# A change to a kernel

A Trainium2 kernel in raw Bass. Each change is traced through the code before it is run; then its result is given, and at the end why.

## The inputs

From the reference program:

~~~python
kernel_name = 'mk_audio_tower_d1_tok_audfeat1024_r4_1b0c00'
~~~

The reference program's inputs, by name, type and shape:

~~~text
x: float32 [16, 375, 256]
L0_tok_W: float32 [256, 768]
L0_tok_b: float32 [256]
L0_attn_Wi: float32 [768, 256]
L0_attn_conv_w: float32 [384, 1, 4]
L0_attn_conv_b: float32 [384]
L0_attn_Wg: float32 [768, 384]
L0_attn_bg: float32 [768]
L0_attn_forget_base: float32 [384]
L0_attn_Wo: float32 [256, 384]
L0_ffn_w1: float32 [1024, 256]
L0_ffn_b1: float32 [1024]
L0_ffn_w2: float32 [256, 1024]
L0_ffn_b2: float32 [256]
~~~

## The kernel

This version passes the check below. Parts that the changes do not touch are left out, as marked.

~~~python
from contextlib import ExitStack
import concourse.bass as bass
from concourse import mybir
ALU = mybir.AluOpType
ACT = mybir.ActivationFunctionType
F32 = mybir.dt.float32
F32R = mybir.dt.float32r
P = 128
NSEQ = 16
T_IN = 375
DIM = 256
SHIFTS = (0, 3, 6)
T = T_IN - SHIFTS[-1]
# ... lines 14 to 16 left out
NT = T // TT
KX = DIM // P
HID = 384
KH = HID // P
FF = 1024
KF = FF // P
# ... lines 23 to 25 left out
NTOK = 3
NJ = len(SHIFTS) * KX
# ... lines 28 to 32 left out
LN_EPS = 1e-5
BETA_EPS = 1e-6
GATE_C = -8.0
# ... lines 36 to 42 stand in the diff
BANK_T2 = (2, 3)
BANK_TOK = (7, 0, 1)
BANK_TOK_SECOND = (2, 3, 4)
BANK_E_FIRST = (5, 6, 4, 2, 3, 1, 5, 6)
BANK_E = (2, 3, 1, 5, 6, 4, 2, 3)
# ... lines 48 to 54 stand in the diff
BANK_E_LAST = (5, 6, 1, 2, 3, 4, 5, 6)
BANK_FFN_LAST = {-2: (2, 3, 4), -1: (7, 0, 1)}
BANK_U = (7, 0, 1)
# ... lines 58 to 61 left out
def need(eng, sem, value):
    if isinstance(value, int) and value <= 0:
        return
    eng.wait_ge(sem, value)
# ... lines 66 to 69 left out
def tok_banks(n):
    return BANK_TOK_SECOND if at(n, 1) else BANK_TOK
def e_banks(n):
# ... lines 73 to 79 stand in the diff
        def sem(name):
            return ctx.enter_context(nc.semaphore(name))
        ps = ctx.enter_context(nc.psum_tensor("ps", [P, 8, 512], F32))
        gw_h, gw_l = sb("gw_h", [P, 5, KX, DIM], F32R), sb("gw_l", [P, 5, KX, DIM], F32R)
        wi_h, wi_l = sb("wi_h", [P, KX, 2 * HID], F32R), sb("wi_l", [P, KX, 2 * HID], F32R)
        wg_h, wg_l = sb("wg_h", [P, KH, 2 * HID], F32R), sb("wg_l", [P, KH, 2 * HID], F32R)
        wo_h, wo_l = sb("wo_h", [P, KH, DIM], F32R), sb("wo_l", [P, KH, DIM], F32R)
        w1_sign = sb("w1_sign", [P, KX, FF], F32R)
        w2_sign = sb("w2_sign", [P, KF, DIM], F32R)
        par = sb("par", [P, S_COLS])
        row = sb("row", [P, 2, DIM])
        alpha1 = sb("alpha1", [P, KF])
        alpha2 = sb("alpha2", [P, DIM])
# ... lines 93 to 96 left out
        ones = sb("ones", [P, P])
        mhalf = sb("mhalf", [P, NT])
        ln_bias = sb("ln_bias", [P, 1])
        x_raw = sb("x_raw", [P, 2, KX, T_IN])
        v = sb("v", [P, 5, KX, TT])
        v_h, v_l = sb("v_h", [P, 5, KX, TT], F32R), sb("v_l", [P, 5, KX, TT], F32R)
        x_h, x_l = (a[:, :, :, :].rearrange("p j k t -> p (j k t)")[:, 0:KX * T_IN].rearrange("p (a b) -> p a b", a=KX)
                    for a in (v_h, v_l))
        h = sb("h", [P, NH, NT, DIM])
        sums = sb("sums", [P, 3, NT, DIM])
        outb, ffn_s = sums[:, 0:2], sums[:, 2]
        flat_sums = sums[:, :, :, :].rearrange("p s t d -> p (s t d)")
        stage_a = flat_sums[:, 0:KX * FF]
        xn = sb("xn", [P, NT, DIM])
        stats = [sb(f"stats{j}", [P, NT, 6]) for j in (0, 1)]
        moment = [sb(f"moment{j}", [P, NT, 5]) for j in (0, 1)]
        mean = [sb(f"mean{j}", [P, NT]) for j in (0, 1)]
        var_eps = [sb(f"var_eps{j}", [P, NT]) for j in (0, 1)]
        rstd = [sb(f"rstd{j}", [P, NT]) for j in (0, 1)]
# ... lines 116 to 122 stand in the diff
        beta = sb("beta", [P, KH, T])
        state = sb("state", [P, KH, T])
        flat_beta = beta[:, :, :].rearrange("p a b -> p (a b)")
        stage_o = flat_beta[:, 0:KH * DIM]
        flat_decay, flat_gate = (a[:, :, :, :].rearrange("p s a b -> p (s a b)") for a in (decay, gate))
        tok_r0, tok_r1, tok_r2, tok_dif = (flat_decay[:, k * KX * DIM:(k + 1) * KX * DIM] for k in range(NT + 1))
        tok_sum, tok_mix = (flat_gate[:, a:a + KX * DIM] for a in (KH * T, KH * T + KX * DIM))
        g = sb("g", [P, KF, T])
        stage_c, stage_b = (g[:, :, :].rearrange("p a b -> p (a b)")[:, 0:k] for k in (KH * 2 * HID, KF * DIM))
        g_h, g_l = sb("g_h", [P, KF, T], F32R), sb("g_l", [P, KF, T], F32R)
        flat_gh, flat_gl = (a[:, :, :].rearrange("p a b -> p (a b)") for a in (g_h, g_l))
        tok_wh, tok_wl = (a[:, 0:NJ * DIM].rearrange("p (j o) -> p j o", j=NJ) for a in (flat_gh, flat_gl))
        x1_h, x1_l = (a[:, NJ * DIM:NJ * DIM + KX * T_IN].rearrange("p (a b) -> p a b", a=KX)
                      for a in (flat_gh, flat_gl))
        y0_h, y0_l = (a[:, NJ * DIM:NJ * DIM + KH * T] for a in (flat_gh, flat_gl))
        u15_h, u15_l = (a[:, :, :, :].rearrange("p j k d -> p (j k d)")[:, 0:KH * TP].rearrange("p (a b) -> p a b", a=KH)
                        for a in (gw_h, gw_l))
        flat_uh, flat_ul = (a[:, :, :].rearrange("p a b -> p (a b)")[:, 0:KH * T] for a in (u_h, u_l))
        tok_raw = flat_decay[:, 0:NJ * DIM].rearrange("p (j o) -> p j o", j=NJ)
# ... lines 142 to 148 stand in the diff
        w_hi, w_lo, wi_lo, wg_lo = sem("w_hi"), sem("w_lo"), sem("wi_lo"), sem("wg_lo")
        sp_step, sp_exp = sem("sp_step"), sem("sp_exp")
# ... lines 151 to 157 stand in the diff
        tok_done, h_ready = sem("tok_done"), sem("h_ready")
        bn_ready = [sem("bn_ready1"), sem("bn_ready2")]
        sums_ready, terms_ready = [sem("sums1"), sem("sums2")], [sem("terms1"), sem("terms2")]
        veps_ready, rstd_ready = [sem("veps1"), sem("veps2")], [sem("rstd1"), sem("rstd2")]
        xn1_ready, t1_done, xa_hi, xa_lo = sem("xn1_ready"), sem("t1_done"), sem("xa_hi"), sem("xa_lo")
        gi_done = sem("gi_done")
        tap0_ready, taps, u_hi, u_lo = sem("tap0_ready"), sem("taps"), sem("u_hi"), sem("u_lo")
        gate_ready = sem("gate_ready")
        fg_done, tanh_ready = sem("fg_done"), sem("tanh_ready")
        decay_ready, sq_ready, ln_ready, beta_ready = (
            sem("decay_ready"), sem("sq_ready"), sem("ln_ready"), sem("beta_ready"))
        v_ready, xt_ready, scanned, y_ready, y_hi, y_lo = (
            sem("v_ready"), sem("xt_ready"), sem("scanned"), sem("y_ready"), sem("y_hi"), sem("y_lo"))
        att_done, h2_ready = sem("att_done"), sem("h2_ready")
        xn2_ready, t2_done, xb_hi, xb_lo = sem("xn2_ready"), sem("t2_done"), sem("xb_hi"), sem("xb_lo")
        ff1_done, g_ready, g_hi, g_lo = sem("ff1_done"), sem("g_ready"), sem("g_hi"), sem("g_lo")
        ffn_done, ffn_scaled, outb_ready, out_ready = (
            sem("ffn_done"), sem("ffn_scaled"), sem("outb_ready"), sem("out_ready"))
        def raw(a):
            return a.bitcast(F32)
# ... lines 178 to 205 left out
        def state_by_tile(a, b):
            flat = state[:, :, :].rearrange("p a b -> p (a b)")
# ... lines 208 to 222 left out
        def _(sp_eng):
            def load(n, p):
                need(sp_eng, x_split, n - 1)
                sp_eng.dma_start(x_raw[:, p], xT[n]).then_inc(in_x[p], 16)
            def store(n, p):
                need(sp_eng, out_ready, n + 1)
                sp_eng.dma_start(out[n], outb[0:TT, p]).then_inc(out_stored[p], 16)
            def store_tiles(n, p):
                for t in range(NT):
                    sp_eng.wait_ge(out_ready, n + 1 + t)
                    sp_eng.dma_start(out[n][:, t], outb[0:TT, p, t]).then_inc(out_stored[p], 16)
            load(0, 0)
            for k in range(NTOK):
                cols = slice(k * NJ // NTOK * DIM, (k + 1) * NJ // NTOK * DIM)
                sp_eng.dma_start(flat_decay[:, cols], wtokT[:, cols]).then_inc(in_tok[k], 16)
            load(1, 1)
            sp_eng.dma_start(row[:, :, :], rows.partition_broadcast(P)).then_inc(in_row, 16)
            sp_eng.dma_start(stage_i, wiT).then_inc(in_wi, 16)
# ... lines 241 to 250 stand in the diff
                if exists(i - 1):
                    store(i - 1, 1 - p)
            steps(body)
            store_tiles(NSEQ - 1, (NSEQ - 1) % 2)
            sp_eng.wait_ge(out_stored[0], 16 * (NSEQ // 2))
            sp_eng.wait_ge(out_stored[1], 16 * (NSEQ // 2 - 1 + NT))
        @block.gpsimd
        def _(pool):
            pool.memset(ident[:, :], 0.0).then_inc(ident_zero, 1)
            pool.memset(ones[:, :], 1.0).then_inc(consts_ready, 1)
            pool.memset(mhalf[:, :], -0.5).then_inc(consts_ready, 1)
            pool.memset(ln_bias[:, :], 0.25 * (1.0 + BETA_EPS)).then_inc(consts_ready, 1)
            for padded in (xa_h, xa_l, xb_h, xb_l):
                pool.memset(raw(padded[:, :, T:TP]), 0.0).then_inc(pads_ready, 1)
# ... lines 265 to 268 left out
            def split_x(n, p):
                pool.wait_ge(x_hi, n + 1)
                hi, lo = (x1_h, x1_l) if at(n, 1) else (x_h[:, :, :], x_l[:, :, :])
                pool.tensor_tensor(lo, x_raw[:, p], raw(hi), ALU.subtract).then_inc(x_split, 1)
            def x_differences(n, p):
                pool.wait_ge(in_x[p], 8 * (n - p) + 16)
                pool.wait_ge(x_split, n)
# ... lines 276 to 278 left out
                pool.tensor_tensor(v[:, 1], delays(x, 3), delays(x, 1), ALU.subtract).then_inc(x_diff, 1)
                pool.tensor_tensor(v[:, 2], delays(x, 4), delays(x, 2), ALU.subtract).then_inc(x_diff, 1)
                pool.tensor_tensor(v[:, 0], delays(x, 2), delays(x, 0), ALU.subtract).then_inc(x_diff, 1)
            def x_differences_late(n, p):
                x = x_raw[:, p]
                pool.tensor_tensor(v[:, 3], delays(x, 2), delays(x, 1), ALU.subtract).then_inc(x_diff, 1)
                pool.tensor_tensor(v[:, 4], delays(x, 3), delays(x, 2), ALU.subtract).then_inc(x_diff, 1)
            def terms_low(n):
                pool.wait_ge(x_hi, n + 1)
                pool.tensor_tensor(v_l[:, :, :, :].rearrange("p j k t -> p (j k t)"),
                                   v[:, :, :, :].rearrange("p j k t -> p (j k t)"),
                                   raw(v_h[:, :, :, :]).rearrange("p j k t -> p (j k t)"),
                                   ALU.subtract).then_inc(x_split, 1)
            def rsqrt(n, which, tiles=slice(0, NT)):
                pool.wait_ge(veps_ready[which], norm_step(n, which, tiles))
                pool.tensor_tensor(rstd[which][0:TT, tiles], var_eps[which][0:TT, tiles], mhalf[0:TT, tiles],
                                   ALU.pow).then_inc(rstd_ready[which], 1)
# ... lines 296 to 308 left out
            def body(i, p):
# ... lines 310 to 314 left out
                elif exists(i + 1) and not at(i, 0):
                    if at(i, NSEQ - 2):
                        pool.wait_ge(tok_done, tok_before(NSEQ))
                        for padded in (u15_h, u15_l):
                            pool.memset(raw(padded[:, :, T:TP]), 0.0).then_inc(pads_ready, 1)
# ... lines 320 to 328 left out
            def finish(n, p):
                pool.wait_ge(outb_ready, n + 1)
                pool.wait_ge(ffn_scaled, n + 1)
# ... lines 332 to 365 stand in the diff
            x_differences_late(3, 1)
            pool.wait_ge(in_row, 16)
            steps(body)
        @block.scalar
        def _(act):
            act.dma_start(par[:, :], params).then_inc(in_par, 16)
            act.wait_ge(sp_step, 2)
            act.activation(sp[:, 2], sp[:, 1], ACT.Exp, scale=-1.0).then_inc(sp_exp, 1)
            def hi_part(dst, src, arrived):
                act.wait_ge(arrived, 16)
                act.activation(dst, src, ACT.Copy).then_inc(w_hi, 1)
            def signs(sign, staged, arrived):
                act.wait_ge(arrived, 16)
                act.activation(sign[:, :, :].rearrange("p a b -> p (a b)"), staged[:, :], ACT.Sign).then_inc(
                    signs_ready, 1)
            def magnitudes(k, staged):
                act.wait_ge(signs_ready, k)
                act.activation(staged[:, :], staged[:, :], ACT.Abs).then_inc(abs_ready, 1)
            def x_part(n, p):
# ... lines 385 to 388 left out
                act.activation(dst, x_raw[:, p], ACT.Copy).then_inc(x_hi, 1)
            def terms_high(n):
                act.wait_ge(x_terms, 3 * (n - DIRECT) + 3)
                act.wait_ge(tok_done, tok_before(n))
                act.activation(v_h[:, :, :, :].rearrange("p j k t -> p (j k t)"),
                               v[:, :, :, :].rearrange("p j k t -> p (j k t)"), ACT.Copy).then_inc(x_hi, 1)
            def outer_weights(tap_scale, j):
                tap, scale = tap_scale
                cols = slice(tap * KX * DIM, (tap + 1) * KX * DIM)
                for dst, whole in ((gw_h, flat_gh), (gw_l, flat_gl)):
                    act.activation(dst[:, j].rearrange("p k d -> p (k d)"), raw(whole[:, cols]), ACT.Copy,
# ... lines 400 to 406 left out
                                   scale=scale).then_inc(gw_hi, 1)
            x_part(0, 0)
            for k in range(NTOK):
# ... lines 410 to 419 stand in the diff
                    act.wait_ge(t1_done, 2 * n + c + 1)
                    if c == 0:
                        need(act, gi_done, 6 * n)
                    act.activation(by_time(xa_h[:, c, 0:T]), by_tile(ps[:, banks[c], 0:T]), ACT.Copy).then_inc(xa_hi, 1)
# ... lines 424 to 429 stand in the diff
                    act.activation(uc[:, n % 2, c], ps[:, BANK_U[c], 0:T], ACT.Identity,
                                   scale=par[:, S_CONVW + TAPS * c + 3:S_CONVW + TAPS * c + 4],
                                   bias=par[:, S_CONVB + c:S_CONVB + c + 1]).then_inc(tap0_ready, 1)
            def gate_gelu(n, p, chunks=GATE_ORDER):
                act.wait_ge(gi_done, 6 * n + 2 * KH)
                need(act, y_ready, y_before(n - 1))
                for c in chunks:
                    act.activation(gate[:, p, c], ps[:, BANK_GATE[c], 0:T], ACT.Gelu).then_inc(gate_ready, 1)
            def u_parts(n, chunks=range(KH)):
# ... lines 439 to 443 left out
                for c in chunks:
                    act.wait_ge(taps, 9 * n + 3 * (c + 1) if at(n, 0) or at(n, 1) or at(n, NSEQ - 1) else 9 * n + 6 + c + 1)
                    act.activation(u_terms(n)[0][:, c, 0:T], uc[:, n % 2, c], ACT.Copy).then_inc(u_hi, 1)
# ... lines 447 to 456 left out
            def xb_parts(n, banks=BANK_T2):
                for c in range(KX):
# ... lines 459 to 461 left out
                    act.activation(xb_h[:, c, 0:T], ps[:, banks[c], 0:T], ACT.Copy).then_inc(xb_hi, 1)
            def decays(n):
# ... lines 464 to 472 left out
                else:
                    act.wait_ge(decay_ready, 3 * n + 3)
                    need(act, xt_ready, n)
                    if at(n, 0):
                        act.wait_ge(w_lo, NTOK + 1)
# ... lines 478 to 506 left out
                    if k == 0:
                        need(act, att_done, 3 * n)
                    act.activation(y_by_tile(gated_parts(n)[0], a, b), state_by_tile(a, b), ACT.Copy).then_inc(y_hi, 1)
# ... lines 510 to 523 stand in the diff
                xa_parts(1, BANK_T1_SECOND)
                gates_tanh(0, [KH])
                magnitudes(2, stage_b)
                last_tap(1)
# ... lines 528 to 532 left out
                act.wait_ge(sp_step, SP_STEPS)
# ... lines 534 to 554 left out
            def body(i, p):
# ... lines 556 to 559 left out
                if at(i, 1):
# ... lines 561 to 565 left out
                    act.wait_ge(w_lo, NTOK + 1)
                    act.wait_ge(alpha_ready, 1)
# ... lines 568 to 604 left out
        def _(dve):
# ... lines 606 to 610 left out
            dve.wait_ge(in_par, 16)
# ... lines 612 to 619 left out
            def softplus_begin():
                sp_op(dve.memset(sp[:, 5], 0.0))
                dve.wait_ge(sp_exp, 1)
                sp_op(dve.tensor_scalar(sp[:, 3], sp[:, 2], 2.0, None, ALU.add))
                sp_op(dve.reciprocal(sp[:, 4], sp[:, 3]))
                sp_op(dve.tensor_tensor(sp[:, 2], sp[:, 2], sp[:, 4], ALU.mult))
                sp_op(dve.tensor_tensor(sp[:, 3], sp[:, 2], sp[:, 2], ALU.mult))
                for k in range(SP_TERMS, SP_SPLIT, -1):
                    series(k)
            def softplus_end():
                for k in range(SP_SPLIT, 0, -1):
                    series(k)
                sp_op(dve.scalar_tensor_tensor(out=sp[:, 4], in0=sp[:, 4], scalar=1.0, in1=sp[:, 2],
                                               op0=ALU.add, op1=ALU.mult))
                sp_op(dve.tensor_scalar(sp[:, 0], base, 0.0, 0.5 * GATE_C, ALU.max, ALU.mult))
                sp_op(dve.scalar_tensor_tensor(out=decay_c[:, :], in0=sp[:, 4], scalar=GATE_C, in1=sp[:, 0],
                                               op0=ALU.mult, op1=ALU.add))
                assert step[0] == SP_STEPS
            def lo_part(k, dst, src, hi):
                dve.wait_ge(w_hi, k)
# ... lines 640 to 646 stand in the diff
            def add_tok(n, p, tiles=range(NT)):
                for t in tiles:
                    dve.wait_ge(tok_done, 3 * n + t + 1)
                    if t == 0:
                        need(dve, outb_ready, n - NH + 1)
                    dve.tensor_tensor(h[0:TT, n % NH, t], ps[0:TT, tok_banks(n)[t], 0:DIM], row[0:TT, 0],
                                      ALU.add).then_inc(h_ready, 1)
                    dve.wait_ge(h_ready, 3 * n + t + 1)
                    dve.bn_stats(stats[0][0:TT, t], h[0:TT, n % NH, t]).then_inc(bn_ready[0], 1)
            def tok_outputs(n, stage):
                hn, pst = h[0:TT, n % NH], [ps[0:TT, b] for b in tok_banks(n)]
                done, had = tok_before(n), 3 * DIRECT + 8 * (n - DIRECT)
                m1, m2, m4 = pst[0][:, 0:DIM], pst[0][:, DIM:2 * DIM], pst[2][:, 0:DIM]
                m3, m0 = pst[1][:, 0:DIM], pst[1][:, DIM:2 * DIM]
# ... lines 661 to 665 left out
                if stage == 0:
# ... lines 667 to 669 left out
                    dve.tensor_tensor(hn[:, 1], hn[:, 0], m2, ALU.subtract).then_inc(h_ready, 1)
                    dve.tensor_tensor(hn[:, 2], hn[:, 0], m2, ALU.add).then_inc(h_ready, 1)
                    dve.wait_ge(tok_done, done + 4)
                    dve.wait_ge(h_ready, had + 3)
                    out(4, 1, dve.scalar_tensor_tensor(out=hn[:, 1], in0=m3, scalar=2.0, in1=hn[:, 1],
                                                       op0=ALU.mult, op1=ALU.add))
                    out(5, None, dve.tensor_tensor(hn[:, 0], m0, hn[:, 2], ALU.add))
                    out(6, 0, dve.tensor_tensor(hn[:, 0], m3, hn[:, 0], ALU.add))
                else:
                    dve.wait_ge(tok_done, done + 5)
                    out(7, None, dve.tensor_tensor(hn[:, 2], m4, hn[:, 2], ALU.add))
                    out(8, 2, dve.scalar_tensor_tensor(out=hn[:, 2], in0=m3, scalar=4.0, in1=hn[:, 2],
                                                       op0=ALU.mult, op1=ALU.add))
            def x_combine(n, p):
                k = n - DIRECT
                dve.wait_ge(x_diff, 5 * k + 5)
                dve.scalar_tensor_tensor(out=v[:, 0:3:2], in0=v[:, 0:2], scalar=-2.0, in1=v[:, 1:3],
                                         op0=ALU.mult, op1=ALU.add).then_inc(x_terms, 1)
                dve.scalar_tensor_tensor(out=v[:, 3], in0=v[:, 3], scalar=-2.0, in1=v[:, 4],
                                         op0=ALU.mult, op1=ALU.add).then_inc(x_terms, 1)
# ... lines 690 to 699 stand in the diff
                dve.scalar_tensor_tensor(out=tok_mix, in0=tok_r2, scalar=4.0, in1=tok_mix,
                                         op0=ALU.mult, op1=ALU.add).then_inc(tok_mixed, 1)
            def mix_differences():
                dve.wait_ge(tok_mixed, 3)
                dve.scalar_tensor_tensor(out=tok_dif, in0=tok_r1, scalar=-2.0, in1=tok_sum,
                                         op0=ALU.mult, op1=ALU.add).then_inc(tok_mixed, 1)
            def mixed_low(ks):
                for k in ks:
# ... lines 708 to 710 left out
                    dve.scalar_tensor_tensor(out=gw_l[:, j].rearrange("p k d -> p (k d)"), in0=src, scalar=scale,
                                             in1=raw(gw_h[:, j]).rearrange("p k d -> p (k d)"),
                                             op0=ALU.mult, op1=ALU.subtract).then_inc(gw_lo, 1)
            def moments(n, which, tiles=slice(0, NT)):
                st, mo = stats[which][0:TT, tiles], moment[which][0:TT, tiles]
                k = norm_step(n, which, tiles)
                dve.wait_ge(bn_ready[which], 3 * n + tiles.stop)
                dve.tensor_tensor(mo[:, :, 0:2], st[:, :, 1:3], st[:, :, 4:6], ALU.add).then_inc(sums_ready[which], 1)
                dve.tensor_tensor(mo[:, :, 2], st[:, :, 1], st[:, :, 4], ALU.subtract).then_inc(sums_ready[which], 1)
                dve.wait_ge(sums_ready[which], 2 * k)
                dve.tensor_scalar(mo[:, :, 3], mo[:, :, 1], 1.0 / DIM, LN_EPS, ALU.mult,
                                  ALU.add).then_inc(terms_ready[which], 1)
                dve.scalar_tensor_tensor(out=mo[:, :, 4], in0=mo[:, :, 2], scalar=0.25, in1=mo[:, :, 2],
                                         op0=ALU.mult, op1=ALU.mult).then_inc(terms_ready[which], 1)
                dve.tensor_scalar(mean[which][0:TT, tiles], mo[:, :, 0], 0.5, None, ALU.mult).then_inc(
                    terms_ready[which], 1)
                dve.wait_ge(terms_ready[which], 3 * k)
                dve.tensor_tensor(var_eps[which][0:TT, tiles], mo[:, :, 3], mo[:, :, 4], ALU.add).then_inc(
                    veps_ready[which], 1)
            def norm(n, p, which, xn, ready, transposed, tiles=slice(0, NT)):
                dve.wait_ge(rstd_ready[which], norm_step(n, which, tiles))
                need(dve, transposed, 2 * n)
                for t in range(NT)[tiles]:
                    dve.tensor_scalar(xn[0:TT, t], h[0:TT, n % NH, t], mean[which][0:TT, t:t + 1],
                                      rstd[which][0:TT, t:t + 1], ALU.subtract, ALU.mult).then_inc(ready, 1)
            def xa_low(n, banks):
                for c in range(KX):
                    dve.wait_ge(xa_hi, 2 * n + c + 1)
                    dve.tensor_tensor(by_time(xa_l[:, c, 0:T]), by_tile(ps[:, banks[c], 0:T]),
                                      by_time(raw(xa_h[:, c, 0:T])), ALU.subtract).then_inc(xa_lo, 1)
# ... lines 741 to 748 left out
            def tap(n, c, d):
                w = S_CONVW + TAPS * c + 3 - d
                dve.scalar_tensor_tensor(out=uc[:, n % 2, c, d:T], in0=ps[:, BANK_U[c], 0:T - d],
                                         scalar=par[:, w:w + 1], in1=uc[:, n % 2, c, d:T],
                                         op0=ALU.mult, op1=ALU.add).then_inc(taps, 1)
# ... lines 754 to 759 stand in the diff
                            dve.wait_ge(tap0_ready, 3 * n + c + 1)
                        else:
                            dve.wait_ge(taps, 9 * n + 3 * c + d - 1)
                        tap(n, c, d)
                u_low(n, [1, 2])
            def u_low(n, chunks=range(KH)):
                for c in chunks:
                    dve.wait_ge(u_hi, 3 * n + c + 1)
                    uh, ul = u_terms(n)
                    dve.tensor_tensor(ul[:, c, 0:T], uc[:, n % 2, c], raw(uh[:, c, 0:T]), ALU.subtract).then_inc(u_lo, 1)
            def input_term(n):
                dve.wait_ge(tanh_ready, 6 * n + 6)
                dve.scalar_tensor_tensor(out=state[:, :, :], in0=state[:, :, :], scalar=1.0, in1=uc[:, n % 2],
                                         op0=ALU.add, op1=ALU.mult).then_inc(v_ready, 1)
            def xb_low(n, banks=BANK_T2):
                for c in range(KX):
                    dve.wait_ge(xb_hi, 2 * n + c + 1)
                    dve.tensor_tensor(xb_l[:, c, 0:T], ps[:, banks[c], 0:T], raw(xb_h[:, c, 0:T]),
                                      ALU.subtract).then_inc(xb_lo, 1)
# ... lines 779 to 785 left out
            def recur(n, chunks=range(KH)):
                dve.wait_ge(xt_ready, n + 1)
                for c in chunks:
                    dve.tensor_tensor_scan(state[:, c], decay[:, n % 2, c], state[:, c], 0.0, ALU.mult,
                                           ALU.add).then_inc(scanned, 1)
            def gated(n, p, k=0):
# ... lines 792 to 795 left out
                dve.tensor_tensor(state[:, a:b], state[:, a:b], gate[:, p, a:b], ALU.mult).then_inc(y_ready, 1)
            def y_low(n, k=0):
# ... lines 798 to 800 left out
                dve.tensor_tensor(y_by_tile(yl, a, b), state_by_tile(a, b), y_by_tile(raw(yh), a, b),
                                  ALU.subtract).then_inc(y_lo, 1)
            def ffn_low(n, half):
# ... lines 804 to 810 left out
                dve.tensor_tensor(g_l[:, a:b], g[:, a:b], raw(g_h[:, a:b]), ALU.subtract).then_inc(g_lo, 1)
            def add_att(n, p):
                banks = BANK_ATT_LAST if at(n, NSEQ - 1) else BANK_ATT
                for t in range(NT):
                    dve.wait_ge(att_done, 3 * n + t + 1)
                    dve.tensor_tensor(h[0:TT, n % NH, t], h[0:TT, n % NH, t], ps[0:TT, banks[t], 0:DIM],
                                      ALU.add).then_inc(h2_ready, 1)
# ... lines 818 to 820 left out
                moments(n, 1)
            def scale_ffn(n):
                dve.wait_ge(ffn_done, n + 1)
                need(dve, out_ready, n)
                for t in range(NT):
# ... lines 826 to 851 stand in the diff
                mixed_low((2,))
                x_combine(3, 1)
                scale_input(0)
                recur(0, range(0, 2))
                gated(0, 0, 0)
                recur(0, range(2, KH))
                gated(0, 0, 1)
# ... lines 859 to 868 stand in the diff
                for c in range(KH):
                    dve.wait_ge(decay_ready, 3 * n + c + 1)
                    ins = dve.tensor_tensor(beta[:, c], decay[:, n % 2, c], decay[:, n % 2, c], ALU.mult)
# ... lines 872 to 874 left out
                def input_chunk(c):
                    dve.wait_ge(tanh_ready, 6 * n + KH + c + 1)
                    dve.scalar_tensor_tensor(out=state[:, c], in0=state[:, c], scalar=1.0, in1=uc[:, n % 2, c],
                                             op0=ALU.add, op1=ALU.mult).then_inc(v_ready, 1)
                def scale_chunk(c):
# ... lines 880 to 882 left out
                    dve.tensor_tensor(state[:, c], state[:, c], beta[:, c], ALU.mult).then_inc(xt_ready, 1)
                def scan_chunk(c):
                    dve.wait_ge(xt_ready, n + 1 + c)
                    dve.tensor_tensor_scan(state[:, c], decay[:, n % 2, c], state[:, c], 0.0, ALU.mult,
                                           ALU.add).then_inc(scanned, 1)
                def gated_chunk(c):
# ... lines 889 to 891 left out
                    dve.tensor_tensor(state[:, c], state[:, c], gate[:, p, c], ALU.mult).then_inc(y_ready, 1)
                def low_chunk(c):
                    dve.wait_ge(y_hi, y_before(n) + 1 + c)
                    dve.tensor_tensor(y_chunk_by_tile(flat_ul, c), state_chunk_by_tile(c),
                                      y_chunk_by_tile(raw(flat_uh), c), ALU.subtract).then_inc(y_lo, 1)
# ... lines 897 to 993 left out
            for t in range(NT):
                dve.wait_ge(ffn_done, n + 1 + t)
                dve.tensor_tensor(ffn_s[0:TT, t], ffn_tile(n, t), alpha2[0:TT, :],
                                  ALU.mult).then_inc(ffn_scaled, 1)
                dve.wait_ge(ffn_scaled, n + 1 + t)
                dve.tensor_tensor(outb[0:TT, p, t], outb[0:TT, p, t], ffn_s[0:TT, t], ALU.add).then_inc(out_ready, 1)
        @block.tensor
        def _(pe):
# ... lines 1002 to 1005 left out
            def busy(bank, n):
                for _ in range(n):
                    pe.matmul(ps[:, bank, 0:P], ones[:, :], ones[:, :], start=True, stop=True)
            def A_first():
                def add(t, j, which):
# ... lines 1011 to 1017 stand in the diff
                            add(t, j, which)
                pe.wait_ge(x_hi, 1)
# ... lines 1020 to 1036 stand in the diff
                    pe.wait_ge(gw_hi, 7)
                    pe.wait_ge(gw_lo, 3)
                for m, j in enumerate(Y_TERMS):
                    bank, half = tok_banks(n)[(0, 0, 1, 1, 2)[m]], (0, 1, 0, 1, 0)[m]
                    if half == 0:
                        pe.wait_ge(tanh_ready, 6 * (n - 1) + (1, 0, 2, 0, 3)[m])
                    for k in range(KX):
                        vh, vl, gh, gl = v_h[:, j, k], v_l[:, j, k], gw_h[:, j, k], gw_l[:, j, k]
                        ins = split_product(ps[0:TT, bank, half * DIM:(half + 1) * DIM],
                                            [(vh, gh), (vh, gl), (vl, gh)], k == 0, k == KX - 1)
                    ins.then_inc(tok_done, 1)
            def A(n, tiles=range(NT)):
                if at(n, 0):
                    return A_first()
                pe.wait_ge(x_split, n + 1)
# ... lines 1052 to 1054 left out
                for t in tiles:
                    if not at(n, 1):
                        need(pe, tanh_ready, 6 * (n - 1) + t + (3 if at(n, 2) else 1))
                    for j in range(NJ):
                        xh, xl = (delayed(x, j % KX, t + j // KX) for x in xs)
                        ins = split_product(ps[0:TT, tok_banks(n)[t], 0:DIM],
                                            [(xh, tok_wh[:, j]), (xh, tok_wl[:, j]), (xl, tok_wh[:, j])],
                                            j == 0, j == NJ - 1)
                    ins.then_inc(tok_done, 1)
            def transposes(n, xn, ready, banks, done):
                for t in range(NT):
                    pe.wait_ge(ready, 3 * n + t + 1)
                    for c in range(KX):
                        ins = pe.transpose(ps[:, banks[c], t * TT:(t + 1) * TT], xn[0:TT, t, c * P:(c + 1) * P],
                                           ident[0:TT, 0:TT])
                        if t == NT - 1:
                            ins.then_inc(done, 1)
            def B(n, prev, ms=range(2 * KH)):
                for m in ms:
# ... lines 1074 to 1079 stand in the diff
                        pe.wait_ge(tanh_ready, m + 2 if m else KH)
                    bank = BANK_U[m] if m < KH else BANK_GATE[m - KH]
                    f0 = HID + m * P if m < KH else (m - KH) * P
                    for k in range(KX):
                        wh, wl = wi_h[:, k, f0:f0 + P], wi_l[:, k, f0:f0 + P]
                        if m == 0:
                            pe.wait_ge(xa_lo, 2 * n + k + 1)
                        ins = split_product(ps[:, bank, 0:TP], [(wh, xa_h[:, k]), (wl, xa_h[:, k]), (wh, xa_l[:, k])],
                                            k == 0, k == KX - 1)
                    ins.then_inc(gi_done, 1)
            def gate_part(n, m, k):
                wh, wl = wg_h[:, k, m * P:(m + 1) * P], wg_l[:, k, m * P:(m + 1) * P]
                uh, ul = u_terms(n)
                return split_product(ps[:, fg_banks(n)[m], 0:TP], [(wh, uh[:, k]), (wl, uh[:, k]), (wh, ul[:, k])],
# ... lines 1094 to 1200 left out
            def F(n):
# ... lines 1202 to 1207 left out
                split_product(ffn_tile(n, 1), ffn_pairs(1, 0, KF)).then_inc(ffn_done, 1)
# ... lines 1209 to 1244 left out
            busy(BANK_FFN, WARM_UP)
            A(0)
            A(1, (0, 1))
# ... lines 1248 to 1254 stand in the diff
            pe.wait_ge(pads_ready, 6)
            def body(i, p):
                if at(i, 0):
# ... lines 1258 to 1282 left out
                    F_low(i - 1, 3)
                    return
                C_forget(i)
# ... lines 1286 to 1298 stand in the diff
                    D(0, -1)
                    A(2, (1, 2))
                    pe.wait_ge(alpha_ready, 2)
# ... lines 1302 to 1322 left out
def chunked(a, k):
    import numpy as np
    return np.ascontiguousarray(a.reshape(k, P, a.shape[1]).transpose(1, 0, 2).reshape(P, k * a.shape[1]))
def kernel(x, L0_tok_W, L0_tok_b, L0_attn_Wi, L0_attn_conv_w, L0_attn_conv_b, L0_attn_Wg, L0_attn_bg,
           L0_attn_forget_base, L0_attn_Wo, L0_ffn_w1, L0_ffn_b1, L0_ffn_w2, L0_ffn_b2):
    import numpy as np
    import concourse.bacc as bacc
    from concourse.bass_utils import run_bass_kernel_spmd
    def cols(v):
        return np.asarray(v).reshape(-1, P).T
    conv_w = np.asarray(L0_attn_conv_w).reshape(KH, P, TAPS).transpose(1, 0, 2).reshape(P, KH * TAPS)
    order = [t for k in range(NT) for t in range(T_IN) if t // NR % NT == k]
    arrays = {
        "xT": np.ascontiguousarray(np.asarray(x).reshape(NSEQ, T_IN, KX, P).transpose(0, 3, 2, 1)[..., order]),
        "wtokT": chunked(np.asarray(L0_tok_W).T, NJ),
        "wiT": chunked(np.asarray(L0_attn_Wi).T, KX),
# ... lines 1339 to 1344 stand in the diff
        "rows": np.ascontiguousarray(np.stack([np.asarray(L0_tok_b), np.asarray(L0_ffn_b2)])),
    }
    nc = bacc.Bacc("TRN2", target_bir_lowering=False, num_devices=1)
    args = [nc.dram_tensor(name, a.shape, F32, kind="ExternalInput").ap() for name, a in arrays.items()]
    out = nc.dram_tensor("out", (NSEQ, TT, NT, DIM), F32, kind="ExternalOutput").ap()
    tower(nc, *args, out)
    r = run_bass_kernel_spmd(nc, [arrays], core_ids=[0])
    rows_first = np.asarray(r.results[0]["out"]).reshape(NSEQ, NQ, NR, NT, DIM)
    return np.ascontiguousarray(rows_first.transpose(0, 1, 3, 2, 4)).reshape(NSEQ, T, DIM)
~~~

## The check

Each version is built for the chip and then run in the instruction-level simulator with its race detector on. The run must end, and the outputs must be finite and agree with the reference within bounds. A version can fail by a data race, a semaphore race, a deadlock, NaN or inf, wrong values, a read of memory that it has not written, or a refusal by the build. The simulator fills memory that was never written with NaN and refuses most reads of bytes that still belong to an earlier tile. The race detector takes semaphore waits and drains, with what follows from them, as order. Queue order serves between TensorE's matmuls and transposes, except in the row-tile case below; on another engine it does not order a compute instruction's write after an earlier compute instruction's read, whatever the distance. It also counts as data races, when nothing orders them, two engines on one PSUM bank and 32-partition quadrant, reads included; two matmuls from different row tiles of one tiling mode into one bank and quadrant; and two Pool instructions in which different Q7 cores both read or both write the same 16 partitions, the cores being counted from each operand's start partition. A wait on an engine's compute instruction covers its earlier compute instructions. Most reads of SBUF or PSUM bytes last written under another tensor's name are refused, padding included.

## Change 1, to the kernel above

~~~diff
--- before.py
+++ after.py
@@ -36,7 +36,7 @@
 S_CONVW, S_CONVB, S_BG, S_BASE, S_B1 = 0, 12, 15, 21, 24
 S_COLS = 32
 WARM_UP = 11
-SP_STEPS, SP_TERMS, SP_SPLIT = 20, 9, 2
+SP_STEPS, SP_TERMS, SP_SPLIT = 20, 9, 9
 BANK_FG = (7, 0, 1, 5, 6, 4)
 BANK_FG_FIRST = (5, 6, 7, 4, 2, 3)
 BANK_FG_SECOND = (5, 6, 7, 0, 1, 4)
@@ -48,7 +48,7 @@
 BANK_T1 = (7, 0)
 BANK_T1_FIRST = (5, 6)
 BANK_T1_SECOND = (0, 1)
-BANK_ALPHA = (2, 3)
+BANK_ALPHA = 3
 BANK_E_NEXT_LAST = (7, 0, 1, 5, 6, 4, 7, 0)
 BANK_ATT_LAST = (1, 5, 6)
 BANK_T2_LAST = (7, 0)
@@ -73,7 +73,7 @@
     return BANK_E_FIRST if at(n, 0) else BANK_E_NEXT_LAST if at(n, NSEQ - 2) else BANK_E_LAST if at(n, NSEQ - 1) else BANK_E
 def at(i, k):
     return isinstance(i, int) and i == k
-def tower(nc, xT, wtokT, wiT, wgT, woT, w1T, w2T, params, rows, out):
+def tower(nc, xT, wtokT, wiT, wgT, woT, w1T, w1N, w2T, params, rows, out):
     with ExitStack() as ctx:
         def sb(name, shape, dt=F32):
             return ctx.enter_context(nc.sbuf_tensor(name, shape, dt))
@@ -116,7 +116,8 @@
         xa_h, xa_l = sb("xa_h", [P, KX, TP], F32R), sb("xa_l", [P, KX, TP], F32R)
         xb_h, xb_l = sb("xb_h", [P, KX, TP], F32R), sb("xb_l", [P, KX, TP], F32R)
         uc = sb("uc", [P, 2, KH, T])
-        stage_i = uc[:, :, :, :].rearrange("p s a b -> p (s a b)")[:, 0:KX * 2 * HID]
+        stage_i = uc[:, :, :, :].rearrange("p s a b -> p (s a b)")[:, 2 * KH * T - KX * 2 * HID:]
+        wi_raw = stage_i.rearrange("p (a b) -> p a b", a=KX)
         u_h, u_l = sb("u_h", [P, KH, TP], F32R), sb("u_l", [P, KH, TP], F32R)
         gate = sb("gate", [P, 2, KH, T])
         decay = sb("decay", [P, 2, KH, T])
@@ -142,7 +143,7 @@
         in_x = [sem("in_x0"), sem("in_x1")]
         in_tok = [sem(f"in_tok{k}") for k in range(NTOK)]
         in_wi, in_wg, in_wo = sem("in_wi"), sem("in_wg"), sem("in_wo")
-        in_w1, in_w2, in_par, in_row = sem("in_w1"), sem("in_w2"), sem("in_par"), sem("in_row")
+        in_w1, in_w1n, in_w2, in_par, in_row = sem("in_w1"), sem("in_w1n"), sem("in_w2"), sem("in_par"), sem("in_row")
         out_stored = [sem("out_stored0"), sem("out_stored1")]
         consts_ready, ident_zero, ident_ready, pads_ready = (
             sem("consts_ready"), sem("ident_zero"), sem("ident_ready"), sem("pads_ready"))
@@ -151,7 +152,8 @@
         signs_ready = sem("signs_ready")
         folded = sem("folded")
         g_hi_last = sem("g_hi_last")
-        abs_ready, alpha_sum, alpha_ready = sem("abs_ready"), sem("alpha_sum"), sem("alpha_ready")
+        abs_ready, w1_summed, alpha_sum, alpha_ready = (
+            sem("abs_ready"), sem("w1_summed"), sem("alpha_sum"), sem("alpha_ready"))
         x_hi, x_split = sem("x_hi"), sem("x_split")
         x_diff, x_terms = sem("x_diff"), sem("x_terms")
         tok_mixed, gw_hi, gw_lo = sem("tok_mixed"), sem("gw_hi"), sem("gw_lo")
@@ -241,10 +243,12 @@
             sp_eng.dma_start(stage_c, wgT).then_inc(in_wg, 16)
             sp_eng.dma_start(stage_a, w1T).then_inc(in_w1, 16)
             sp_eng.dma_start(stage_o, woT).then_inc(in_wo, 16)
-            sp_eng.wait_ge(w_hi, NTOK + 2)
+            sp_eng.wait_ge(w_hi, NTOK + 3)
             sp_eng.wait_ge(wg_lo, KH)
             sp_eng.dma_start(stage_b, w2T).then_inc(in_w2, 16)
             load(2, 0)
+            sp_eng.wait_ge(signs_ready, 1)
+            sp_eng.dma_start(stage_a, w1N).then_inc(in_w1n, 16)
             def body(i, p):
                 if exists(i + 3):
                     load(i + 3, 1 - p)
@@ -332,34 +336,30 @@
                 pool.tensor_tensor(outb[0:TT, p], outb[0:TT, p], ffn_s[0:TT], ALU.add).then_inc(out_ready, 1)
             def fold_w2():
                 half = KF * DIM // 2
-                pool.wait_ge(abs_ready, 2)
+                pool.wait_ge(abs_ready, 1)
                 for k in range(3):
                     pool.tensor_tensor(stage_b[:, 0:half], stage_b[:, 0:half], stage_b[:, half:2 * half],
                                        ALU.add).then_inc(folded, 1)
-                    pool.wait_ge(folded, k + 2)
+                    pool.wait_ge(folded, k + 1)
                     half //= 2
-            def fold_w1():
-                pool.wait_ge(abs_ready, 1)
-                pool.tensor_tensor(stage_a[:, 0:FF], stage_a[:, 0:FF], stage_a[:, FF:2 * FF],
-                                   ALU.add).then_inc(folded, 1)
             def wg_low(k):
-                pool.wait_ge(w_hi, NTOK + 2)
+                pool.wait_ge(w_hi, NTOK + 3)
                 pool.tensor_tensor(wg_l[:, k], stage_c[:, k * 2 * HID:(k + 1) * 2 * HID], raw(wg_h[:, k]),
                                    ALU.subtract).then_inc(wg_lo, 1)
-            split_x(0, 0)
-            split_x(1, 1)
-            pool.wait_ge(w_hi, NTOK + 1)
-            pool.tensor_tensor(wi_l[:, :, :].rearrange("p a b -> p (a b)"), stage_i,
-                               raw(wi_h[:, :, :]).rearrange("p a b -> p (a b)"), ALU.subtract).then_inc(wi_lo, 1)
+            def wi_low(k, part):
+                pool.wait_ge(w_hi, NTOK + 1 + k)
+                cols = slice(part * HID, (part + 1) * HID)
+                pool.tensor_tensor(wi_l[:, :, cols], wi_raw[:, :, cols], raw(wi_h[:, :, cols]), ALU.subtract).then_inc(wi_lo, 1)
             rsqrt(0, 0)
             pool.wait_ge(xn1_ready, NT)
+            wi_low(0, 1)
+            wi_low(1, 0)
             wg_low(1)
             wg_low(2)
             for padded in (u_h, u_l):
                 pool.memset(raw(padded[:, :, T:TP]), 0.0).then_inc(pads_ready, 1)
             rsqrt(1, 0)
             pool.wait_ge(xn1_ready, 2 * NT)
-            fold_w1()
             fold_w2()
             split_x(2, 0)
             x_differences(3, 1)
@@ -410,10 +410,11 @@
                 js = slice(k * NJ // NTOK, (k + 1) * NJ // NTOK)
                 hi_part(tok_wh[:, js], tok_raw[:, js], in_tok[k])
             x_part(1, 1)
-            hi_part(wi_h[:, :, :].rearrange("p a b -> p (a b)"), stage_i, in_wi)
             inner_weights((0, 1))
+            for part in (1, 0):
+                cols = slice(part * HID, (part + 1) * HID)
+                hi_part(wi_h[:, :, cols], wi_raw[:, :, cols], in_wi)
             hi_part(wg_h[:, :, :].rearrange("p a b -> p (a b)"), stage_c, in_wg)
-            signs(w1_sign, stage_a, in_w1)
             inner_weights((2,))
             def xa_parts(n, banks):
                 for c in range(KX):
@@ -424,6 +425,8 @@
             def last_tap(n, chunks=range(KH)):
                 for c in chunks:
                     act.wait_ge(gi_done, 6 * n + c + 1)
+                    if at(n, 0) and c == 1:
+                        act.wait_ge(wi_lo, 2)
                     if c == 0:
                         need(act, v_ready, n - 1)
                         need(act, u_lo, 3 * n)
@@ -510,14 +513,14 @@
             act.wait_ge(in_par, 16)
             xa_parts(0, BANK_T1_FIRST)
             act.preload_act_table_set("gelu_and_others")
-            magnitudes(1, stage_a)
             last_tap(0)
             u_parts(0, [0])
             hi_part(wo_h[:, :, :].rearrange("p a b -> p (a b)"), stage_o, in_wo)
             u_parts(0, [1])
-            signs(w2_sign, stage_b, in_w2)
+            signs(w1_sign, stage_a, in_w1)
             u_parts(0, [2])
             gate_gelu(0, 0)
+            signs(w2_sign, stage_b, in_w2)
             def first(i, p):
                 act.wait_ge(tok_mixed, 5)
                 gates_tanh(0, range(KH))
@@ -640,7 +643,11 @@
                 dve.tensor_tensor(dst, src, raw(hi), ALU.subtract).then_inc(w_lo, 1)
             def flat(a):
                 return a[:, :, :].rearrange("p a b -> p (a b)")
-            softplus_begin()
+            def split_x(n, p):
+                dve.wait_ge(x_hi, n + 1)
+                hi, lo = (x1_h, x1_l) if at(n, 1) else (x_h[:, :, :], x_l[:, :, :])
+                dve.tensor_tensor(lo, x_raw[:, p], raw(hi), ALU.subtract).then_inc(x_split, 1)
+            split_x(0, 0)
             for k in range(NTOK):
                 js = slice(k * NJ // NTOK, (k + 1) * NJ // NTOK)
                 lo_part(k + 1, tok_wl[:, js], tok_raw[:, js], tok_wh[:, js])
@@ -690,10 +697,11 @@
                 dve.wait_ge(x_terms, 3 * k + 2)
                 dve.scalar_tensor_tensor(out=v[:, 4], in0=delays(x_raw[:, p], 1), scalar=-2.0, in1=v[:, 4],
                                          op0=ALU.mult, op1=ALU.add).then_inc(x_terms, 1)
-            def mix_weights():
+            def mix_begin():
                 dve.tensor_tensor(tok_sum, tok_r0, tok_r2, ALU.add).then_inc(tok_mixed, 1)
                 dve.scalar_tensor_tensor(out=tok_mix, in0=tok_r1, scalar=2.0, in1=tok_r0,
                                          op0=ALU.mult, op1=ALU.add).then_inc(tok_mixed, 1)
+            def mix_end():
                 dve.wait_ge(tok_mixed, 1)
                 dve.tensor_tensor(tok_sum, tok_sum, tok_r1, ALU.add).then_inc(tok_mixed, 1)
                 dve.wait_ge(tok_mixed, 2)
@@ -754,6 +762,8 @@
             def conv_by_chunk(n):
                 for c in range(KH):
                     if c == 2:
+                        if at(n, 0):
+                            moments(1, 0)
                         u_low(n, [0])
                     for d in range(1, TAPS):
                         if d == 1:
@@ -826,26 +836,33 @@
                     ins = dve.tensor_tensor(ffn_s[0:TT, t], ffn_tile(n, t), alpha2[0:TT, :], ALU.mult)
                 ins.then_inc(ffn_scaled, 1)
             def wg_low(k):
-                dve.wait_ge(w_hi, NTOK + 2)
+                dve.wait_ge(w_hi, NTOK + 3)
                 dve.tensor_tensor(wg_l[:, k], stage_c[:, k * 2 * HID:(k + 1) * 2 * HID], raw(wg_h[:, k]),
                                   ALU.subtract).then_inc(wg_lo, 1)
-            mix_weights()
+            mix_begin()
+            split_x(1, 1)
+            mix_end()
             dve.wait_ge(in_row, 16)
             add_tok(0, 0)
             moments(0, 0)
-            wg_low(0)
             mix_differences()
             norm(0, 0, 0, xn, xn1_ready, t1_done)
+            wg_low(0)
             add_tok(1, 1, (0, 1))
             xa_low(0, BANK_T1_FIRST)
             add_tok(1, 1, (2,))
-            moments(1, 0)
             conv_by_chunk(0)
             norm(1, 1, 0, xn, xn1_ready, t1_done)
+            softplus_begin()
             softplus_end()
             mixed_low((0, 1))
             xa_low(1, BANK_T1_SECOND)
-            lo_part(NTOK + 3, flat(wo_l), stage_o, flat(wo_h))
+            lo_part(NTOK + 4, flat(wo_l), stage_o, flat(wo_h))
+            dve.wait_ge(in_w1n, 16)
+            dve.tensor_reduce(alpha1[:, :], stage_a.rearrange("p (c d) -> p c d", c=KF), mybir.AxisListType.X, ALU.add,
+                              apply_absolute_value=True).then_inc(w1_summed, 1)
+            dve.wait_ge(w1_summed, 1)
+            dve.tensor_scalar(alpha1[:, :], alpha1[:, :], 1.0 / DIM, None, ALU.mult).then_inc(alpha_ready, 1)
             def first(i, p):
                 conv_by_chunk(1)
                 input_term(0)
@@ -859,10 +876,7 @@
                 y_low(0, 0)
                 y_low(0, 1)
                 dve.wait_ge(alpha_sum, 1)
-                dve.tensor_scalar(alpha1[:, :], ps[:, BANK_ALPHA[0], 0:2 * KF:2], 1.0 / DIM, None,
-                                  ALU.mult).then_inc(alpha_ready, 1)
-                dve.wait_ge(alpha_sum, 2)
-                dve.tensor_scalar(alpha2[:, :], ps[:, BANK_ALPHA[1], 0:DIM], 1.0 / FF, None,
+                dve.tensor_scalar(alpha2[:, :], ps[:, BANK_ALPHA, 0:DIM], 1.0 / FF, None,
                                   ALU.mult).then_inc(alpha_ready, 1)
             def last(i, p):
                 n = NSEQ - 1
@@ -1011,7 +1025,7 @@
                     xh, xl = (delayed(x, j % KX, t + j // KX) for x in (x_h, x_l))
                     pairs = [(xh, tok_wh[:, j]), (xh, tok_wl[:, j]), (xl, tok_wh[:, j])]
                     return split_product(ps[0:TT, BANK_TOK[t], 0:DIM], [pairs[w] for w in which],
-                                         j == 0 and 0 in which, j == NJ - 1 and 2 in which)
+                                         j == 0 and 0 in which, j == NJ - 1 and 1 in which)
                 def add_all(k, which):
                     for t in range(NT):
                         for j in range(k * NJ // NTOK, (k + 1) * NJ // NTOK):
@@ -1020,17 +1034,13 @@
                 for k in range(NTOK):
                     pe.wait_ge(w_hi, k + 1)
                     add_all(k, (0,))
-                pe.wait_ge(w_lo, 1)
-                add_all(0, (1,))
                 pe.wait_ge(x_split, 1)
-                add_all(0, (2,))
-                add_all(1, (2,))
-                pe.wait_ge(w_lo, 2)
-                add_all(1, (1,))
-                pe.wait_ge(w_lo, 3)
+                for k in range(NTOK):
+                    add_all(k, (2,))
+                pe.wait_ge(w_lo, NTOK)
                 for t in range(NT):
-                    for j in range(2 * NJ // NTOK, NJ):
-                        ins = add(t, j, (1, 2))
+                    for j in range(NJ):
+                        ins = add(t, j, (1,))
                     ins.then_inc(tok_done, 1)
             def A_terms(n):
                 if n == DIRECT:
@@ -1074,6 +1084,8 @@
                     held = {2: 5, 3: 3, 4: 4, 5: 2} if at(prev, 0) else {2: 2, 3: 6, 4: 7, 5: 5}
                     if exists(prev) and m in held:
                         pe.wait_ge(g_ready, 8 * prev + held[m] + 1)
+                    if at(n, 0) and m in (0, KH):
+                        pe.wait_ge(wi_lo, 1 + m // KH)
                     if at(n, 0) and m >= KH:
                         pe.wait_ge(h_ready, NT + m - KH + 1)
                     if at(n, 1) and m in (0, 3, 4):
@@ -1248,7 +1260,6 @@
             pe.wait_ge(ident_ready, 1)
             transposes(0, xn, xn1_ready, BANK_T1_FIRST, t1_done)
             A(1, (2,))
-            pe.wait_ge(wi_lo, 1)
             pe.wait_ge(pads_ready, 4)
             B(0, -1)
             pe.wait_ge(wg_lo, KH)
@@ -1286,13 +1297,9 @@
                 if at(i, 1):
                     C_input(i)
                     pe.wait_ge(consts_ready, 3)
-                    pe.wait_ge(folded, 4)
+                    pe.wait_ge(folded, 3)
                     pe.wait_ge(gate_ready, 6)
-                    for c in range(KF):
-                        ins = pe.matmul(ps[:, BANK_ALPHA[0], 2 * c:2 * c + 2], stage_a[:, c * P:(c + 1) * P],
-                                        ones[:, 0:2], start=True, stop=True)
-                    ins.then_inc(alpha_sum, 1)
-                    pe.matmul(ps[:, BANK_ALPHA[1], 0:DIM], ones[:, :], stage_b[:, 0:DIM], start=True,
+                    pe.matmul(ps[:, BANK_ALPHA, 0:DIM], ones[:, :], stage_b[:, 0:DIM], start=True,
                               stop=True).then_inc(alpha_sum, 1)
                     pe.wait_ge(w_lo, NTOK + 1)
                     A(2, (0,))
@@ -1339,6 +1346,7 @@
         "wgT": chunked(np.asarray(L0_attn_Wg).T, KH),
         "woT": chunked(np.asarray(L0_attn_Wo).T, KH),
         "w1T": chunked(np.asarray(L0_ffn_w1).T, KX),
+        "w1N": chunked(np.asarray(L0_ffn_w1), KF),
         "w2T": chunked(np.asarray(L0_ffn_w2).T, KF),
         "params": np.ascontiguousarray(np.concatenate(
             [conv_w, cols(L0_attn_conv_b), cols(L0_attn_bg), cols(L0_attn_forget_base), cols(L0_ffn_b1)], axis=1)),
~~~

### Trace

1. The hunks, in order.
- `SP_SPLIT` goes 2 to 9. `BANK_ALPHA` goes (2, 3) to 3. `tower` gains `w1N`.
- `stage_i` moves to the end of `uc`, with a 3-D view `wi_raw`.
- New semaphores `in_w1n` and `w1_summed`.
- SP: the `w_hi` wait becomes NTOK + 3. A `w1N` DMA into `stage_a` follows `signs_ready` 1.
- Pool: `fold_w1` goes, the `folded` and `abs_ready` counts drop, `wi_low(k, part)` is added, and `split_x(0)` and `split_x(1)` leave.
- ACT: the wi high part becomes two halves after `inner_weights((0, 1))`. `last_tap(0)` waits on `wi_lo` 2. The signs move and the magnitudes of `stage_a` go.
- DVE: takes splits 0 and 1, `mix_weights` is cut in two, and `moments(1, 0)` moves into `conv_by_chunk(0)`. `softplus_begin` and `wg_low(0)` move. `alpha1` comes from `tensor_reduce`. `alpha2` waits on `alpha_sum` 1.
- PE: the `A_first` order changes, `wi_lo` waits move into `B`, and the alpha1 matmuls go.
- Host: the `w1N` array.

2. Softplus. The old `softplus_begin` ran series 9..3 and the end ran 2..1. Now `range(9, 9, -1)` is empty and the end runs 9..1. The nine calls come in the same order, so the total of 20 behind `assert step[0] == SP_STEPS` is unchanged. ACT's exp needs `sp_step` 2, from DVE lines before the move. DVE needs nothing later from ACT than `sp_exp` 1, which is early. This closes.

3. Placement of `stage_i`. `uc` has 2·3·369 = 2214 columns and `stage_i` has 2·768 = 1536, so it occupies 678..2213. `last_tap(0)` writes 0..368 for c = 0, clear of it, then 369..737 for c = 1, which overlaps. Could that overwrite unread weights? `act.wait_ge(wi_lo, 2)` precedes c = 1. Value 2 comes after both Pool reads, and Pool waited for `w_hi` 5, which covers both ACT reads. The c = 2 write, and `uc[:, 1]` later, follow the same wait. Safe.

4. `w_hi` values: tok 1, 2, 3; wi part 1 = 4; part 0 = 5; wg = 6; wo = 7. `wi_low(0, 1)` waits 4 for part 1 and `wi_low(1, 0)` waits 5 for part 0. Both `wg_low` wait 6, SP waits 6, and `lo_part(NTOK + 4, ...)` waits 7. All match.

5. `B(0)`. m = 0 uses `f0 = HID`, so part 1, waiting `wi_lo` 1. m = 3 uses `f0 = 0`, so part 0, waiting `1 + 3 // 3` = 2. The hi halves are covered through Pool's waits. `B(1)` comes later on the same queue. Closed.

6. Does Pool reach `wi_low` before ACT needs it? Pool waits `rsqrt(0, 0)` and `xn1_ready` 3. DVE's `norm(0)` needs `rstd` and the `moments(0)` results. Those need `tok_done` 1..3, which need `w_hi` 3, `x_split` 1 and `w_lo` 3. None depends on `wi_lo` or `w_hi` 4. The moved `wg_low(0)` waits `w_hi` 6 after `norm(0)`. ACT reaches wg after `inner_weights((0, 1))`, whose waits are left out. Even a wait for `tok_mixed` 5 would be met by `mix_differences`, which stands before `wg_low(0)`. No cycle.

7. `x_split` now has two incrementing engines: DVE gives 1 and 2, Pool gives 3. Can a wait be met by the wrong one? Pool's `split_x(2, 0)` comes after `pool.wait_ge(xn1_ready, 2 * NT)`. That is met by DVE's `norm(1)`, and a wait on an engine's compute instruction covers its earlier compute instructions. So 3 follows 2. The same wait orders Pool's write of `x_l` after DVE's. `load(2, 0)` waits 1 and `load(3, 1)` waits 2, and each value now covers DVE's read of the raw input. Closed.

8. `split_x(1, 1)` on DVE waits `x_hi` 2. ACT's `x_part(1, 1)` precedes `inner_weights`, so no wait on `tok_mixed` blocks it. `mix_begin` leaves `tok_mixed` at 2, and `mix_end` waits 1 and 2 as before. `tok_sum`'s first write is covered by `tok_mixed` 1.

9. `A_first`. Pair 0 runs for all k with start at j = 0, then pair 2 for all k after `x_split` 1, then pair 1 after `w_lo` 3 with stop at j = 5. Each of the 3·6·3 terms appears once. Banks 7, 0, 1 each hold one group, so no start clears a neighbour's bits, which the Trainium skill's PSUM page warns of. `tok_done` still rises three times.

10. `moments(1, 0)` at c = 2 of `conv_by_chunk(0)`. `bn_ready` 6 is already due, as all of `add_tok(1)` was issued earlier. It overwrites `mean[0]`, read by `norm(0)`. `xa_low(0)` waited `xa_hi`, which follows `t1_done` and `xn1_ready` 3, so those reads are covered. Pool's `rsqrt(1, 0)` then feeds `norm(1)`. Its earlier instructions need `w_hi` 6 only, and ACT has passed that before `last_tap(0)`. Closed.

11. Signs and folding. `signs_ready` is 1 after w1 and 2 after w2, the same order as before. `magnitudes(2, stage_b)` gives `abs_ready` 1, and `fold_w2` waits 1. Folds give 1, 2, 3 with waits `k + 1`; widths 1024, 512, 256 leave `stage_b[:, 0:256]`. PE waits `folded` 3. ACT's `signs(w2_sign)` needs `in_w2`, and SP issues that DMA after `w_hi` 6 and `wg_lo` 3, both reached earlier. SP's wait for `signs_ready` 1 stands after the w2 DMA and `load(2, 0)`, so it holds neither back. No cycle.

12. `w1N` is `chunked(w1, KF)`: [128, 8·256] = 2048 columns, the width of `stage_a`. The DMA follows ACT's last read of w1T by `signs_ready` 1. DVE waits `in_w1n` 16. The reduce over d gives sum |w1[c·128 + p, d]| at `alpha1[p, c]`, the same layout that the old matmul produced, then 1/DIM. The skill's rule that a same-engine read after write needs a semaphore is met by `dve.wait_ge(w1_summed, 1)`. Free-axis reduce with fp32 in SBUF is a legal VectorE operation; the Trainium skill does not say how the absolute-value flag is spelled, and the builder's signature is not shown.

13. Later writers of `stage_a` are `outb` and `ffn_s`. The first writer of `outb` is left out. DVE's own wait on `w1_summed` covers its read for later DVE writes, and Pool or ACT after any later DVE increment is covered too.

14. Alpha on PE. The matmul into bank 3 keeps its `gate_ready` 6 and `consts_ready` 3 waits and gives `alpha_sum` 1, which DVE awaits. `alpha_ready` is 1 from alpha1 and 2 from alpha2, as ACT (1) and PE (2) expect. ACT's earlier pass of value 1 frees no buffer visibly: its writes of `g` over `stage_b` follow `ff1_done`, from PE after the fold matmul and `alpha_ready` 2. Bank 2 merely loses a use.

15. Arguments: the dict order xT, wtokT, wiT, wgT, woT, w1T, w1N, w2T, params, rows matches `tower`.

16. Weighing up. The riskiest new access is the `last_tap(0)` write of `uc` columns 678 and up over `stage_i`, closed by `act.wait_ge(wi_lo, 2)`. Next is the `w1N` overwrite of `stage_a`, closed by `sp_eng.wait_ge(signs_ready, 1)`. Remaining doubt lies in left-out lines and in the reduce call's form. The forecast is a pass.

Verdict before the run: it passes the check (chance of passing: 86 in 100).

### Result

The version passed the check.

## Why change 1 passed

A near version failed with a data race:

~~~text
RaceCondition: Single-core race (core 0)
WRITE(uc) without proper synchronization with prior op READ(uc) which is Pool instruction #17, but this WRITE is only synchronized with Pool instructions through #16.
Prior Instruction I-154 :  PL TensorTensor wait:S[w_hi]>=5 out=[dt.float32r@wi_l_set:[[1536, 128], [768, 2], [1, 384]]] in=[dt.float32@uc_set:[[2214, 128], [768, 2], [1, 384]], dt.float32@wi_h_set:[[1536, 128], [768, 2], [1, 384]]] op=AluOpType.subtract  update:S[wi_lo]++1
[cut]
~~~

From that version to this one:

~~~diff
--- before.py
+++ after.py
@@ -117,5 +117,5 @@
         xb_h, xb_l = sb("xb_h", [P, KX, TP], F32R), sb("xb_l", [P, KX, TP], F32R)
         uc = sb("uc", [P, 2, KH, T])
-        stage_i = uc[:, :, :, :].rearrange("p s a b -> p (s a b)")[:, 0:KX * 2 * HID]
+        stage_i = uc[:, :, :, :].rearrange("p s a b -> p (s a b)")[:, 2 * KH * T - KX * 2 * HID:]
         wi_raw = stage_i.rearrange("p (a b) -> p a b", a=KX)
         u_h, u_l = sb("u_h", [P, KH, TP], F32R), sb("u_l", [P, KH, TP], F32R)
@@ -426,4 +426,6 @@
                 for c in chunks:
                     act.wait_ge(gi_done, 6 * n + c + 1)
+                    if at(n, 0) and c == 1:
+                        act.wait_ge(wi_lo, 2)
                     if c == 0:
                         need(act, v_ready, n - 1)
@@ -761,4 +763,6 @@
                 for c in range(KH):
                     if c == 2:
+                        if at(n, 0):
+                            moments(1, 0)
                         u_low(n, [0])
                     for d in range(1, TAPS):
@@ -848,5 +852,4 @@
             xa_low(0, BANK_T1_FIRST)
             add_tok(1, 1, (2,))
-            moments(1, 0)
             conv_by_chunk(0)
             norm(1, 1, 0, xn, xn1_ready, t1_done)
~~~

The place most open to breaking is the overlay of `stage_i` on `uc`. `stage_i` now fills columns 678 to 2213. `last_tap(0)` writes 0 to 368 for c = 0, clear of it, and 369 to 737 for c = 1, over columns 678 to 737 of the staged weights. `act.wait_ge(wi_lo, 2)` stands before that write, and both `wi_low` reads on Pool are then complete.

The near version staged at `0:KX * 2 * HID` and had no such wait. The c = 0 write followed `gi_done` 1, which PE gives in `B(0)` after `wi_lo` 1 alone. That covers `wi_low(0, 1)` but not `wi_low(1, 0)`, which reads staged columns 0 to 383 and 768 to 1151. The message names that second read by its wait `w_hi>=5` (I-154), and says the write is synchronized with Pool only through #16 while the read is #17. It does not name the writer; it is likely the `last_tap(0)` activation for c = 0.

The deciding rule comes from the check and the message: a wait on a compute instruction's increment covers that instruction and earlier compute instructions on its engine, not the next. Keeping only the wait, or only the move, was not run. By the code the wait at c == 1 would not cover c = 0 in the old place.

On a chip. No chip run of this version is shown, and a pass in the simulator leaves that open.

The trace in hindsight. Step 3 decided it: it recounted the overlay and found the `wi_lo` 2 wait, the very thing the near version lacked. One statement is false. Step 10 says Pool's "earlier instructions need `w_hi` 6 only". Before `rsqrt(1, 0)` Pool also waits on `veps_ready[0]` in `rsqrt(0, 0)` and on `xn1_ready` 3. Both were covered in step 6, so no cycle follows.

Left-out lines carried step 2 (the early `sp_step` increments), step 6 (waits of `inner_weights`), step 13 (the first `outb` writer) and step 14 (order of the `g` writes and `ff1_done`). The pass settles these for the simulator, and also step 12's doubt about the form of the `tensor_reduce` call.

To carry over. When a staging buffer aliases a work buffer and its reading is split into several instructions, compare each early write's column range with each read, and check that the semaphore value reached before the write covers the last overlapping read.
